# A change to a kernel

A Trainium2 kernel in Tile for eight cores. Each change is traced through the code before it is run; then its result is given, and at the end why.

## The inputs

From the reference program:

~~~python
kernel_name = 'mk_decoder_preln_d1_seqx_r2_d578eb'
~~~

The reference program's inputs, by name, type and shape, before any split over the cores:

~~~text
x: bfloat16 [8, 512, 512]
ctx_1024: bfloat16 [8, 512, 512]
L0_attn_W_attn: bfloat16 [512, 1536]
L0_attn_b_attn: bfloat16 [1536]
L0_attn_W_proj: bfloat16 [512, 512]
L0_attn_b_proj: bfloat16 [512]
L0_attn_q_gamma: bfloat16 [32]
L0_attn_q_beta: bfloat16 [32]
L0_attn_k_gamma: bfloat16 [32]
L0_attn_k_beta: bfloat16 [32]
L0_xattn_Wq: bfloat16 [512, 512]
L0_xattn_bq: bfloat16 [512]
L0_xattn_Wk: bfloat16 [512, 512]
L0_xattn_bk: bfloat16 [512]
L0_xattn_Wv: bfloat16 [512, 512]
L0_xattn_bv: bfloat16 [512]
L0_xattn_Wo: bfloat16 [512, 512]
L0_xattn_bo: bfloat16 [512]
L0_ffn_w_gate: bfloat16 [2048, 512]
L0_ffn_w_up: bfloat16 [2048, 512]
L0_ffn_w_down: bfloat16 [512, 2048]
~~~

## The kernel

This version passes the check below.

~~~python
import contextlib
import concourse.bass as bass
import concourse.tile as tile
from concourse import mybir
DT = mybir.dt
F32, BF16, FP16 = DT.float32, DT.bfloat16, DT.float16
ALU = mybir.AluOpType
AF = mybir.ActivationFunctionType
AX = mybir.AxisListType
MESH = ("core_a", "core_b", "hbm")
P, T, D, H, HD, INNER = 128, 512, 512, 16, 32, 2048
NT = T // P
NC = D // P
UH = 4
NU = NT * H // UH
UT = H // UH
NCH = 8
EPS = 1e-5
NEG = -1e30
CAUSAL = -1e9
SCALE = HD ** -0.5
GROUPS = [list(range(8))]
def input_shard_spec():
    return {
        "x": (MESH, None, None),
        "ctx_1024": (MESH, None, None),
        "L0_ffn_w_gate": (MESH, None),
        "L0_ffn_w_up": (MESH, None),
        "L0_ffn_w_down": (None, MESH),
    }
def kernel(tc, ins, outs):
    nc = tc.nc
    out = outs[0]
    V, S, G, PE = nc.vector, nc.scalar, nc.gpsimd, nc.tensor
    with contextlib.ExitStack() as es:
        cp = es.enter_context(tc.sbuf_pool(name="const", bufs=1))
        wp = es.enter_context(tc.sbuf_pool(name="work", bufs=2))
        sp = es.enter_context(tc.sbuf_pool(name="small", bufs=4))
        ps_a = es.enter_context(tc.psum_pool(name="ps_a", bufs=2))
        ps_b = es.enter_context(tc.psum_pool(name="ps_b", bufs=2))
        ps_d = es.enter_context(tc.psum_pool(name="ps_d", bufs=2))
        ps_o = es.enter_context(tc.psum_pool(name="ps_o", bufs=1))
        ps_m = es.enter_context(tc.psum_pool(name="ps_m", bufs=1))
        pro_stack = contextlib.ExitStack()
        pro = pro_stack.enter_context(tc.sbuf_pool(name="pro", bufs=1))
        wide = [False]
        turn = [0]
        def pm(shape, dtype=F32):
            if not wide[0]:
                return ps_m.tile(shape, dtype, name="m")
            turn[0] += 1
            pool, nm = ((ps_a, "a"), (ps_b, "b"), (ps_a, "a"), (ps_b, "b"), (ps_m, "m"))[turn[0] % 5]
            return pool.tile(shape, dtype, name=nm)
        x_sb = cp.tile([P, NT, D], BF16, name="x_sb")
        xr = ins["x"][0].rearrange("(t p) d -> p t d", p=P)
        nc.sync.dma_start(out=x_sb[:, 0:2], in_=xr[:, 0:2])
        wattn = pro.tile([P, NC, 3 * D], BF16, name="wattn")
        war = ins["L0_attn_W_attn"][:, :].rearrange("(c p) o -> p c o", p=P)
        for c in range(NC):
            nc.scalar.dma_start(out=wattn[:, c], in_=war[:, c])
        nc.sync.dma_start(out=x_sb[:, 2:4], in_=xr[:, 2:4])
        rvec = {}
        for n, w in (("L0_attn_b_attn", 3 * D), ("L0_attn_q_gamma", HD), ("L0_attn_q_beta", HD), ("L0_attn_k_gamma", HD),
                     ("L0_attn_k_beta", HD), ("L0_xattn_bk", D), ("L0_xattn_bv", D), ("L0_xattn_bq", D),
                     ("L0_attn_b_proj", D), ("L0_xattn_bo", D)):
            rvec[n] = cp.tile([1, w], BF16, name="row" + n)
        small = list(rvec)
        def load_rows(names):
            for n in names:
                nc.sync.dma_start(out=rvec[n][:], in_=ins[n][:].unsqueeze(0))
        load_rows(small[0:5])
        ctxT = pro.tile([P, NC, T], BF16, name="ctxT")
        nc.sync.dma_start_transpose(out=ctxT[:], in_=ins["ctx_1024"][0])
        wT = {}
        for n in ("Wk", "Wv", "Wq", "Wo"):
            wT[n] = (pro if n in ("Wk", "Wv") else cp).tile([P, NC, D], BF16, name="wT" + n)
        for n in ("Wk", "Wv"):
            nc.sync.dma_start_transpose(out=wT[n][:], in_=ins["L0_xattn_" + n][:, :])
        load_rows(small[5:])
        wproj = cp.tile([P, NC, D], BF16, name="wproj")
        nc.sync.dma_start(out=wproj[:], in_=ins["L0_attn_W_proj"][:, :].rearrange("(c p) o -> p c o", p=P))
        nc.sync.dma_start_transpose(out=wT["Wq"][:], in_=ins["L0_xattn_Wq"][:, :])
        wl = pro.tile([P, 3, 1024], BF16, name="wl")
        nc.sync.dma_start_transpose(out=wl[:, 0].rearrange("p (c o) -> p c o", c=NC), in_=ins["L0_ffn_w_gate"][:, :])
        nc.sync.dma_start_transpose(out=wl[:, 1].rearrange("p (c o) -> p c o", c=NC), in_=ins["L0_ffn_w_up"][:, :])
        nc.sync.dma_start_transpose(out=wl[:, 2].rearrange("p (c o) -> p c o", c=2), in_=ins["L0_ffn_w_down"][:, :])
        nc.sync.dma_start_transpose(out=wT["Wo"][:], in_=ins["L0_xattn_Wo"][:, :])
        def const(shape, dtype, name, value):
            t = cp.tile(shape, dtype, name=name)
            V.memset(t[:], value)
            return t
        neghalf = const([P, 1], F32, "neghalf", -0.5)
        eps_col = const([P, 1], F32, "eps_col", EPS)
        magic = const([P, 1], F32, "magic", -1536.0)
        ident = const([P, P], BF16, "ident", 0.0)
        G.affine_select(out=ident[:], in_=ident[:], compare_op=ALU.not_equal, fill=1.0, base=0, pattern=[[-1, P]], channel_multiplier=1)
        cmask = const([P, P], BF16, "cmask", 0.0)
        G.affine_select(out=cmask[:], in_=cmask[:], compare_op=ALU.is_ge, fill=CAUSAL, base=0, pattern=[[-1, P]], channel_multiplier=1)
        hmask = const([P, 4], F32, "hmask", 1.0)
        G.affine_select(out=hmask[:], in_=hmask[:], compare_op=ALU.is_ge, fill=0.0, base=0, pattern=[[-HD, 4]], channel_multiplier=1)
        G.affine_select(out=hmask[:], in_=hmask[:], compare_op=ALU.is_ge, fill=0.0, base=HD - 1, pattern=[[HD, 4]], channel_multiplier=-1)
        ones_row = const([1, P], BF16, "ones_row", 1.0)
        ones_bf = const([P, P], BF16, "ones_bf", 1.0)
        ones_f = const([P, P], F32, "ones_f", 1.0)
        blk = const([P, P], BF16, "blk", 1.0 / HD)
        V.tensor_tensor(blk[:].rearrange("p (a b) -> p a b", a=4), blk[:].rearrange("p (a b) -> p a b", a=4),
                        hmask[:].unsqueeze(2).to_broadcast([P, 4, HD]), ALU.mult)
        cen = cp.tile([P, P], BF16, name="cen")
        V.tensor_tensor(cen[:], ident[:], blk[:], ALU.subtract)
        ident16 = cp.tile([P, P], FP16, name="ident16")
        V.tensor_copy(ident16[:], ident[:])
        tgt = cp.tile([P, UH, 8], F32, name="tgt")
        for j in range(8):
            V.memset(tgt[:, :, j:j + 1], float(2 * (31 - j) - T - 1))
        def ln_stats(src):
            st = sp.tile([P, 6], F32, name="st")
            V.bn_stats(st[:], src)
            mv = sp.tile([P, 2], F32, name="mv")
            V.bn_aggr(mv[:], st[:])
            rs = sp.tile([P, 2], F32, name="rs")
            V.tensor_scalar(rs[:, 0:1], mv[:, 1:2], EPS, None, ALU.add)
            G.tensor_tensor(rs[:, 0:1], rs[:, 0:1], neghalf[:], ALU.pow)
            V.tensor_scalar(rs[:, 1:2], mv[:, 0:1], rs[:, 0:1], -1.0, ALU.mult, ALU.mult)
            return rs
        def transpose_tile(dst, src, n):
            for a in range(0, n, 4):
                pt = pm([P, 4, P], BF16)
                for c in range(4):
                    PE.transpose(pt[:, c], src[:, (a + c) * P:(a + c + 1) * P], ident[:])
                S.copy(dst[:, a:a + 4], pt[:])
        def transpose_q(dst, src, n):
            for a in range(0, n, 4):
                pt = pm([P, 4, P], FP16)
                for c in range(4):
                    PE.transpose(pt[:, c], src[:, (a + c) * P:(a + c + 1) * P], ident16[:])
                S.activation(dst[:, a:a + 4], pt[:], AF.Identity, bias=magic[:])
        wide[0] = True
        hT = pro.tile([P, NC, T], BF16, name="hT")
        for t in range(NT):
            rs = ln_stats(x_sb[:, t])
            h = wp.tile([P, D], BF16, name="h")
            S.activation(h[:], x_sb[:, t], AF.Identity, bias=rs[:, 1:2], scale=rs[:, 0:1])
            transpose_tile(hT[:, :, t * P:(t + 1) * P], h[:], NC)
        pc0 = ps_d.tile([P, 20], F32, name="d")
        def column(j, row):
            PE.matmul(pc0[:, j:j + 1], row, ones_row[0:1, 0:1], start=True, stop=True)
        for j in range(8):
            column(j, rvec["L0_attn_b_attn"][:, j * P:(j + 1) * P])
        for j, n in enumerate(("q_gamma", "q_beta", "k_gamma", "k_beta")):
            rep = cp.tile([1, 4, HD], BF16, name="rep" + n)
            V.tensor_copy(rep[:], rvec["L0_attn_" + n][:].unsqueeze(1).to_broadcast([1, 4, HD]))
            column(8 + j, rep[:].rearrange("p a b -> p (a b)"))
        for j in range(4):
            column(12 + j, rvec["L0_xattn_bk"][:, j * P:(j + 1) * P])
            column(16 + j, rvec["L0_xattn_bq"][:, j * P:(j + 1) * P])
        colf = cp.tile([P, 20], F32, name="colf")
        V.tensor_copy(colf[:], pc0[:])
        V.tensor_scalar(colf[:, 8:10], colf[:, 8:10], SCALE, None, ALU.mult)
        V.tensor_scalar(colf[:, 16:20], colf[:, 16:20], SCALE, None, ALU.mult)
        qT = cp.tile([P, 4, T], BF16, name="qT")
        kpad = cp.tile([P, H, T], BF16, name="kpad")
        for b in (0, 4, 1, 5, 2, 6, 3, 7):
            pq = pm([P, T])
            for c in range(NC):
                PE.matmul(pq[:], wattn[:, c, b * P:(b + 1) * P], hT[:, c], start=c == 0, stop=c == NC - 1)
            raw = pro.tile([P, T], BF16, name="qraw", bufs=2)
            V.tensor_scalar(raw[:], pq[:], colf[:, b:b + 1], None, ALU.add)
            pc = ps_d.tile([P, T], F32, name="d")
            PE.matmul(pc[:], cen[:], raw[:], start=True, stop=True)
            sq = pro.tile([P, T], BF16, name="sq", bufs=2)
            S.activation(sq[:], pc[:], AF.Square)
            pv = pm([P, T])
            PE.matmul(pv[:], blk[:], sq[:], start=True, stop=True)
            rstd = pro.tile([P, T], F32, name="rstd", bufs=2)
            S.activation(rstd[:], pv[:], AF.Abs_reciprocal_sqrt, bias=eps_col[:])
            j = 8 if b < 4 else 10
            qn = pro.tile([P, T], BF16, name="qn", bufs=2)
            V.scalar_tensor_tensor(qn[:], pc[:], colf[:, j:j + 1], rstd[:], ALU.mult, ALU.mult)
            if b < 4:
                V.tensor_scalar(qT[:, b], qn[:], colf[:, j + 1:j + 2], None, ALU.add)
            else:
                for r in range(4):
                    G.tensor_scalar(kpad[:, (b - 4) * 4 + r], qn[:], colf[:, j + 1:j + 2], hmask[:, r:r + 1], ALU.add, ALU.mult)
        vaug = cp.tile([P, NT, H, HD + 1], BF16, name="vaug")
        G.memset(vaug[:, :, :, HD:HD + 1], 1.0)
        for t in range(NT):
            pv = pm([P, D])
            for c in range(NC):
                PE.matmul(pv[:], hT[:, c, t * P:(t + 1) * P], wattn[:, c, 2 * D:], start=c == 0, stop=False)
            PE.matmul(pv[:], ones_row[:], rvec["L0_attn_b_attn"][:, 2 * D:], start=False, stop=True)
            S.copy(vaug[:, t, :, 0:HD], pv[:].rearrange("p (h d) -> p h d", h=H))
        xkpad = cp.tile([P, H, T], BF16, name="xkpad")
        xvaug = cp.tile([P, NT, H, HD + 1], BF16, name="xvaug")
        def context_kv():
            for b in range(4):
                pk = pm([P, T])
                for c in range(NC):
                    PE.matmul(pk[:], wT["Wk"][:, c, b * P:(b + 1) * P], ctxT[:, c], start=c == 0, stop=c == NC - 1)
                kt = pro.tile([P, T], BF16, name="qn", bufs=2)
                S.activation(kt[:], pk[:], AF.Identity, bias=colf[:, 12 + b:13 + b])
                for r in range(4):
                    V.tensor_scalar(xkpad[:, b * 4 + r], kt[:], hmask[:, r:r + 1], None, ALU.mult)
            G.memset(xvaug[:, :, :, HD:HD + 1], 1.0)
            for t in range(NT):
                pv = pm([P, D])
                for c in range(NC):
                    PE.matmul(pv[:], ctxT[:, c, t * P:(t + 1) * P], wT["Wv"][:, c], start=c == 0, stop=False)
                PE.matmul(pv[:], ones_row[:], rvec["L0_xattn_bv"][:], start=False, stop=True)
                S.copy(xvaug[:, t, :, 0:HD], pv[:].rearrange("p (h d) -> p h d", h=H))
        wscale = cp.tile([P, 9], F32, name="wscale")
        wall = cp.tile([P, 8, 3, 1024], BF16, name="wall")
        def ffn_weights():
            parts = cp.tile([P, 4], F32, name="wparts")
            V.memset(parts[:], 0.0)
            for wi in range(3):
                junk = pro.tile([P, 1024], BF16, name="junk")
                S.activation(junk[:], wl[:, wi], AF.Abs, accum_out=parts[:, wi:wi + 1])
            allp = cp.tile([P, 8, 4], F32, name="allp")
            with tc.collective(replica_groups=GROUPS, shared_outs=[allp[:]], sems=1) as cc:
                cc.remote_dma_broadcast_einops(allp[:], parts[:], remote_sem=cc.sems[0], repeat="R p f -> S p R f")
                cc.wait_inc(cc.sems[0], 16, acquire=[allp[:]])
            tot = cp.tile([P, 4], F32, name="wtot")
            V.tensor_reduce(tot[:], allp[:].rearrange("p r f -> p f r"), AX.X, ALU.add)
            pt = pm([P, 4])
            PE.matmul(pt[:, 0:3], ones_f[:], tot[:, 0:3], start=True, stop=True)
            V.tensor_scalar(wscale[:, 0:3], pt[:, 0:3], 1.0 / (D * INNER), 1e-5, ALU.mult, ALU.max)
            V.tensor_scalar(wscale[:, 3:6], wscale[:, 0:3], 0.5, None, ALU.mult)
            V.tensor_scalar(wscale[:, 6:9], wscale[:, 0:3], -0.5, None, ALU.mult)
            for wi in range(3):
                neg = pro.tile([P, 1024], BF16, name="junk")
                V.tensor_scalar(neg[:], wl[:, wi], wscale[:, 6 + wi:7 + wi], None, ALU.is_lt)
                V.scalar_tensor_tensor(wl[:, wi], wl[:, wi], wscale[:, 3 + wi:4 + wi], neg[:], ALU.is_gt, ALU.subtract)
            with tc.collective(replica_groups=GROUPS, shared_outs=[wall[:]], sems=1) as cc:
                cc.remote_dma_broadcast_einops(wall[:].rearrange("p r a b -> p r (a b)"), wl[:].rearrange("p a b -> p (a b)"),
                                               remote_sem=cc.sems[0], repeat="R p f -> S p R f")
                cc.wait_inc(cc.sems[0], 16, acquire=[wall[:]])
        x1s, xqs, x2s, osb, selfo = {}, {}, {}, {}, {}
        outr = out.rearrange("r (t p) d -> t p r d", p=P)
        obank = ps_o.tile([P, 3, UH, HD + 1], F32, name="obank")
        def normalize(o, o_ps):
            rec = sp.tile([P, UH, 1], F32, name="rec")
            V.reciprocal(rec[:], o_ps[:, :, HD:HD + 1])
            V.tensor_tensor(o, o_ps[:, :, 0:HD], rec[:].to_broadcast([P, UH, HD]), ALU.mult)
        def project(o, w, brow):
            oT = wp.tile([P, NC, P], BF16, name="oT")
            transpose_tile(oT[:], o[:].rearrange("p h d -> p (h d)"), NC)
            pp = pm([P, D])
            for c in range(NC):
                PE.matmul(pp[:], oT[:, c], w[:, c], start=c == 0, stop=False)
            PE.matmul(pp[:], ones_row[:], brow[:], start=False, stop=True)
            return pp
        def self_head(i, h):
            nk = i + 1
            if h == 0:
                selfo[i] = wp.tile([P, H, HD], BF16, name="o"), sp.tile([P, H], F32, name="mx")
            o, mx = selfo[i]
            if h % UH == 0:
                selfo["ps"] = obank[:, 0]
            s = ps_a.tile([P, T], F32, name="a")
            PE.matmul(s[:, 0:nk * P], qT[:, h // 4, i * P:nk * P], kpad[:, h, 0:nk * P], start=True, stop=False)
            PE.matmul(s[:, i * P:nk * P], ident[:], cmask[:], start=False, stop=True)
            V.tensor_reduce(mx[:, h:h + 1], s[:, 0:nk * P], AX.X, ALU.max)
            dg = wp.tile([P, P], BF16, name="dg", bufs=4)
            G.tensor_scalar(dg[:], ident[:], mx[:, h:h + 1], -1.0, ALU.mult, ALU.mult)
            st = ps_d.tile([P, 4, P], F32, name="d")
            for j in range(nk):
                PE.matmul(st[:, j], kpad[:, h, j * P:(j + 1) * P], qT[:, h // 4, i * P:nk * P], start=True, stop=False)
                PE.matmul(st[:, j], ones_bf[:], dg[:], start=False, stop=j != i)
                if j == i:
                    PE.matmul(st[:, j], cmask[:], ident[:], start=False, stop=True)
            pT = wp.tile([P, 4, P], BF16, name="pT", bufs=3)
            S.activation(pT[:, 0:nk], st[:, 0:nk], AF.Exp)
            for j in range(nk):
                PE.matmul(selfo["ps"][:, h % UH], pT[:, j], vaug[:, j, h], start=j == 0, stop=j == nk - 1)
            if h % UH == UH - 1:
                normalize(o[:, h - UH + 1:h + 1], selfo["ps"])
        def self_out(i):
            pp = project(selfo[i][0], wproj, rvec["L0_attn_b_proj"])
            x1 = wp.tile([P, D], F32, name="x1", bufs=4)
            V.tensor_tensor(x1[:], pp[:], x_sb[:, i], ALU.add)
            rs = ln_stats(x1[:])
            h2 = wp.tile([P, D], BF16, name="h")
            G.tensor_scalar(h2[:], x1[:], rs[:, 0:1], rs[:, 1:2], ALU.mult, ALU.add)
            h2T = wp.tile([P, NC, P], BF16, name="h2T")
            transpose_tile(h2T[:], h2[:], NC)
            xq = wp.tile([P, 4, P], BF16, name="xq", bufs=3)
            pq = pm([P, 4, P])
            for b in range(4):
                for c in range(NC):
                    PE.matmul(pq[:, b], wT["Wq"][:, c, b * P:(b + 1) * P], h2T[:, c], start=c == 0, stop=c == NC - 1)
            for b in range(4):
                S.activation(xq[:, b], pq[:, b], AF.Identity, bias=colf[:, 16 + b:17 + b], scale=SCALE)
            x1s[i], xqs[i] = x1, xq
        negs, y8s, thr, ops, cands, tops = {}, {}, {}, {}, {}, {}
        cnts = cp.tile([P, NU, UH], F32, name="cnts")
        def scores(pool, nm, u, k):
            h = (u % UT) * UH + k
            s = pool.tile([P, T], F32, name=nm)
            PE.matmul(s[:], xqs[u // UT][:, h // 4], xkpad[:, h], start=True, stop=True, skip_group_check=True)
            return s
        def cand(u, k):
            if k == 0:
                cands[u] = wp.tile([P, UH, NCH, 8], F32, name="cands")
                tops[u] = wp.tile([P, UH, 3, 8], F32, name="tops")
            s = scores(ps_a, "a", u, k)
            for c in range(NCH):
                V.max(cands[u][:, k, c], s[:, c * (T // NCH):(c + 1) * (T // NCH)])
            src = cands[u][:, k].rearrange("p c e -> p (c e)")
            for r in range(3):
                V.max(tops[u][:, k, r], src)
                if r < 2:
                    V.match_replace(src, tops[u][:, k, r], src, NEG)
            if k == UH - 1:
                negs[u] = wp.tile([P, UH, 3, 8], F32, name="negs", bufs=3)
                V.tensor_scalar(negs[u][:], tops[u][:], -1.0, None, ALU.mult)
        def below(u, k):
            if k == 0:
                y8s[u] = wp.tile([P, UH, 8], F32, name="y8")
            s = scores(ps_b, "b", u, k)
            sg = wp.tile([P, T], BF16, name="sgn", bufs=4)
            S.activation(sg[:], s[:], AF.Sign, bias=negs[u][:, k, 2, 7:8], accum_out=cnts[:, u, k:k + 1])
            pen = wp.tile([P, T], BF16, name="pen", bufs=4)
            G.tensor_scalar(pen[:], sg[:], 1.0, NEG, ALU.add, ALU.mult)
            PE.matmul(s[:], ident[:], pen[:], start=False, stop=True, skip_group_check=True)
            V.max(y8s[u][:, k], s[:])
            if k == UH - 1:
                oh = wp.tile([P, UH, 8], F32, name="oh")
                V.tensor_tensor(oh[:], cnts[:, u].unsqueeze(2).to_broadcast([P, UH, 8]), tgt[:], ALU.is_equal)
                V.tensor_tensor(oh[:], oh[:], y8s[u][:], ALU.mult)
                thr[u] = sp.tile([P, UH], F32, name="thr")
                V.tensor_reduce(thr[u][:], oh[:], AX.X, ALU.add)
        def attend(u, k):
            h = (u % UT) * UH + k
            i = u // UT
            if k == 0:
                ops[u] = obank[:, 1 + u % 2]
                if i not in osb:
                    osb[i] = wp.tile([P, H, HD], BF16, name="ox")
            s = scores(ps_b, "b", u, k)
            lack = wp.tile([P, T], BF16, name="sgn", bufs=4)
            S.activation(lack[:], s[:], AF.Relu, bias=thr[u][:, k:k + 1], scale=-1.0)
            pen = wp.tile([P, T], BF16, name="pen", bufs=4)
            G.tensor_scalar(pen[:], lack[:], NEG, negs[u][:, k, 0, 0:1], ALU.mult, ALU.add)
            st = ps_d.tile([P, 4, P], F32, name="d")
            for j in range(4):
                PE.matmul(st[:, j], xkpad[:, h, j * P:(j + 1) * P], xqs[i][:, h // 4], start=True, stop=False)
                PE.matmul(st[:, j], pen[:, j * P:(j + 1) * P], ident[:], start=False, stop=True)
            pT = wp.tile([P, 4, P], BF16, name="pT", bufs=3)
            S.activation(pT[:], st[:], AF.Exp)
            for j in range(4):
                PE.matmul(ops[u][:, k], pT[:, j], xvaug[:, j, h], start=j == 0, stop=j == 3)
            if k == UH - 1:
                normalize(osb[i][:, h - UH + 1:h + 1], ops[u])
        fst = {}
        def ffn_in(i):
            pp = project(osb[i], wT["Wo"], rvec["L0_xattn_bo"])
            x2 = fp.tile([P, D], F32, name="x2")
            V.tensor_tensor(x2[:], pp[:], x1s[i][:], ALU.add)
            rs = ln_stats(x2[:])
            h3 = fp.tile([P, D], F32, name="h3")
            G.tensor_scalar(h3[:], x2[:], rs[:, 0:1], rs[:, 1:2], ALU.mult, ALU.add)
            am = sp.tile([P, 4], F32, name="am")
            V.tensor_reduce(am[:, 0:1], h3[:], AX.X, ALU.max, apply_absolute_value=True)
            V.tensor_scalar(am[:, 0:1], am[:, 0:1], 1e-5, 1.0 / 127, ALU.max, ALU.mult)
            V.reciprocal(am[:, 1:2], am[:, 0:1])
            V.tensor_scalar(am[:, 2:3], wscale[:, 0:1], am[:, 0:1], 0.5, ALU.mult, ALU.mult)
            V.tensor_tensor(am[:, 3:4], wscale[:, 1:2], am[:, 0:1], ALU.mult)
            q16 = fp.tile([P, D], FP16, name="q16")
            G.tensor_scalar(q16[:], h3[:], am[:, 1:2], 1536.0, ALU.mult, ALU.add)
            qbT = fp.tile([P, NC, P], BF16, name="qbT")
            transpose_q(qbT[:], q16[:], NC)
            gu = fp.tile([P, INNER], F32, name="gu")
            fst[i] = x2, am, qbT, gu
        def ffn_gate(i, k):
            x2, am, qbT, gu = fst[i]
            pg = pm([P, 512])
            for c in range(NC):
                PE.matmul(pg[:], qbT[:, c], wall[:, 2 * k:2 * k + 2, 0, c * 256:(c + 1) * 256], start=c == 0, stop=c == NC - 1)
            th = fp.tile([P, 512], F32, name="th", bufs=2)
            S.activation(th[:], pg[:], AF.Tanh, scale=am[:, 2:3])
            sg = fp.tile([P, 512], F32, name="sg")
            V.scalar_tensor_tensor(sg[:], th[:], 1.0, pg[:], ALU.add, ALU.mult)
            pu = pm([P, 512])
            for c in range(NC):
                PE.matmul(pu[:], qbT[:, c], wall[:, 2 * k:2 * k + 2, 1, c * 256:(c + 1) * 256], start=c == 0, stop=c == NC - 1)
            V.scalar_tensor_tensor(gu[:, k * 512:(k + 1) * 512], pu[:], am[:, 3:4], sg[:], ALU.mult, ALU.mult)
        def ffn_out(i):
            x2, am, qbT, gu = fst[i]
            am2 = sp.tile([P, 5], F32, name="am2")
            V.tensor_reduce(am2[:, 0:1], gu[:], AX.X, ALU.max, apply_absolute_value=True)
            V.tensor_scalar(am2[:, 0:1], am2[:, 0:1], am[:, 2:3], 1e-5, ALU.mult, ALU.max)
            V.tensor_scalar(am2[:, 0:1], am2[:, 0:1], 1.0 / 127, None, ALU.mult)
            V.reciprocal(am2[:, 1:2], am2[:, 0:1])
            V.tensor_tensor(am2[:, 3:4], am2[:, 1:2], am[:, 2:3], ALU.mult)
            V.tensor_tensor(am2[:, 2:3], wscale[:, 2:3], am2[:, 0:1], ALU.mult)
            g16 = fp.tile([P, INNER], FP16, name="g16")
            V.tensor_scalar(g16[:], gu[:], am2[:, 3:4], 1536.0, ALU.mult, ALU.add)
            gqT = fp.tile([P, 16, P], BF16, name="gqT")
            transpose_q(gqT[:], g16[:], 16)
            pd = pm([P, D])
            for c in range(16):
                PE.matmul(pd[:], gqT[:, c], wall[:, c // 2, 2, (c % 2) * 512:(c % 2) * 512 + 512], start=c == 0, stop=c == 15)
            x3 = wp.tile([P, D], BF16, name="x3")
            V.scalar_tensor_tensor(x3[:], pd[:], am2[:, 2:3], x2[:], ALU.mult, ALU.add)
            gath = fp.tile([P, 8, D], BF16, name="gath")
            with tc.collective(replica_groups=GROUPS, shared_outs=[gath[:]], sems=1) as cc:
                cc.remote_dma_broadcast_einops(gath[:], x3[:], remote_sem=cc.sems[0], repeat="R p f -> S p R f")
                cc.wait_inc(cc.sems[0], 16, acquire=[gath[:]])
            nc.sync.dma_start(out=outr[i], in_=gath[:])
        for h in range(H):
            self_head(0, h)
        self_out(0)
        context_kv()
        ffn_weights()
        wide[0] = False
        pro_stack.close()
        fp = es.enter_context(tc.sbuf_pool(name="ffn", bufs=1))
        for step in range(-1, NU + 1):
            si, sq_ = (step + 1) // UT + 1, (step + 1) % UT
            for k in range(UH):
                if 0 <= step < NU:
                    below(step, k)
                if step + 1 < NU:
                    cand(step + 1, k)
                if step - 1 >= 0:
                    attend(step - 1, k)
                if si < NT:
                    self_head(si, sq_ * UH + k)
            if si < NT and sq_ == UT - 1:
                self_out(si)
            fi, fq = (step - 1) // UT, (step - 1) % UT
            if step >= 1 and fq == UT - 1:
                if step == NU:
                    wide[0] = True
                    ffn_in(fi)
                    for k in range(4):
                        ffn_gate(fi, k)
                    ffn_out(fi)
                else:
                    ffn_in(fi)
            elif step >= UT + 1:
                fi -= 1
                if fq < 2:
                    ffn_gate(fi, 2 * fq)
                    ffn_gate(fi, 2 * fq + 1)
                else:
                    ffn_out(fi)
~~~

## The check

Each version is built for the chip and then run in the instruction-level simulator with its race detector on. The run must end, and the outputs must be finite and agree with the reference within bounds. A version can fail by a data race, a semaphore race, a deadlock, NaN or inf, wrong values, a read of memory that it has not written, or a refusal by the build. The simulator fills memory that was never written with NaN and refuses most reads of bytes that still belong to an earlier tile. Tile gives a tile its slot at its first write; tiles of one tag take their slots in the order in which the code first writes them, while other ready work may be reordered; a deadlock over slots is found when the kernel is built. The race detector takes semaphore waits and drains, with what follows from them, as order. Queue order serves between TensorE's matmuls and transposes, except in the row-tile case below; on another engine it does not order a compute instruction's write after an earlier compute instruction's read, whatever the distance. It also counts as data races, when nothing orders them, two engines on one PSUM bank and 32-partition quadrant, reads included; two matmuls from different row tiles of one tiling mode into one bank and quadrant; and two Pool instructions in which different Q7 cores both read or both write the same 16 partitions, the cores being counted from each operand's start partition. A wait on an engine's compute instruction covers its earlier compute instructions. Most reads of SBUF or PSUM bytes last written under another tensor's name are refused, padding included.

## Change 1, to the kernel above

~~~diff
--- before.py
+++ after.py
@@ -36,11 +36,12 @@
         cp = es.enter_context(tc.sbuf_pool(name="const", bufs=1))
         wp = es.enter_context(tc.sbuf_pool(name="work", bufs=2))
         sp = es.enter_context(tc.sbuf_pool(name="small", bufs=4))
-        ps_a = es.enter_context(tc.psum_pool(name="ps_a", bufs=2))
-        ps_b = es.enter_context(tc.psum_pool(name="ps_b", bufs=2))
+        ps_a = es.enter_context(tc.psum_pool(name="ps_a", bufs=1))
+        ps_b = es.enter_context(tc.psum_pool(name="ps_b", bufs=1))
+        ps_e = es.enter_context(tc.psum_pool(name="ps_e", bufs=1))
         ps_d = es.enter_context(tc.psum_pool(name="ps_d", bufs=2))
         ps_o = es.enter_context(tc.psum_pool(name="ps_o", bufs=1))
-        ps_m = es.enter_context(tc.psum_pool(name="ps_m", bufs=1))
+        ps_m = es.enter_context(tc.psum_pool(name="ps_m", bufs=2))
         pro_stack = contextlib.ExitStack()
         pro = pro_stack.enter_context(tc.sbuf_pool(name="pro", bufs=1))
         wide = [False]
@@ -49,7 +50,7 @@
             if not wide[0]:
                 return ps_m.tile(shape, dtype, name="m")
             turn[0] += 1
-            pool, nm = ((ps_a, "a"), (ps_b, "b"), (ps_a, "a"), (ps_b, "b"), (ps_m, "m"))[turn[0] % 5]
+            pool, nm = ((ps_a, "a"), (ps_b, "b"), (ps_m, "m"), (ps_e, "e"), (ps_m, "m"))[turn[0] % 5]
             return pool.tile(shape, dtype, name=nm)
         x_sb = cp.tile([P, NT, D], BF16, name="x_sb")
         xr = ins["x"][0].rearrange("(t p) d -> p t d", p=P)
@@ -241,124 +242,163 @@
             rec = sp.tile([P, UH, 1], F32, name="rec")
             V.reciprocal(rec[:], o_ps[:, :, HD:HD + 1])
             V.tensor_tensor(o, o_ps[:, :, 0:HD], rec[:].to_broadcast([P, UH, HD]), ALU.mult)
-        def project(o, w, brow):
-            oT = wp.tile([P, NC, P], BF16, name="oT")
-            transpose_tile(oT[:], o[:].rearrange("p h d -> p (h d)"), NC)
+        ov = {}
+        def out_transpose(key, o):
+            ov[key] = wp.tile([P, NC, P], BF16, name="oT")
+            transpose_tile(ov[key][:], o[:].rearrange("p h d -> p (h d)"), NC)
+        def out_project(key, w, brow):
             pp = pm([P, D])
             for c in range(NC):
-                PE.matmul(pp[:], oT[:, c], w[:, c], start=c == 0, stop=False)
+                PE.matmul(pp[:], ov[key][:, c], w[:, c], start=c == 0, stop=False)
             PE.matmul(pp[:], ones_row[:], brow[:], start=False, stop=True)
-            return pp
-        def self_head(i, h):
+            ov[key] = pp
+        def ln_mean_var(src):
+            st = sp.tile([P, 6], F32, name="st")
+            V.bn_stats(st[:], src)
+            mv = sp.tile([P, 2], F32, name="mv")
+            V.bn_aggr(mv[:], st[:])
+            rs = sp.tile([P, 2], F32, name="rs")
+            V.tensor_scalar(rs[:, 0:1], mv[:, 1:2], EPS, None, ALU.add)
+            G.tensor_tensor(rs[:, 0:1], rs[:, 0:1], neghalf[:], ALU.pow)
+            return mv, rs
+        def ln_apply(dst, src, mv, rs):
+            V.tensor_scalar(rs[:, 1:2], mv[:, 0:1], rs[:, 0:1], -1.0, ALU.mult, ALU.mult)
+            G.tensor_scalar(dst, src, rs[:, 0:1], rs[:, 1:2], ALU.mult, ALU.add)
+        sv = {}
+        def self_max(i, h):
             nk = i + 1
             if h == 0:
                 selfo[i] = wp.tile([P, H, HD], BF16, name="o"), sp.tile([P, H], F32, name="mx")
-            o, mx = selfo[i]
-            if h % UH == 0:
-                selfo["ps"] = obank[:, 0]
-            s = ps_a.tile([P, T], F32, name="a")
+            mx = selfo[i][1]
+            s = ps_e.tile([P, T], F32, name="e")
             PE.matmul(s[:, 0:nk * P], qT[:, h // 4, i * P:nk * P], kpad[:, h, 0:nk * P], start=True, stop=False)
             PE.matmul(s[:, i * P:nk * P], ident[:], cmask[:], start=False, stop=True)
             V.tensor_reduce(mx[:, h:h + 1], s[:, 0:nk * P], AX.X, ALU.max)
             dg = wp.tile([P, P], BF16, name="dg", bufs=4)
             G.tensor_scalar(dg[:], ident[:], mx[:, h:h + 1], -1.0, ALU.mult, ALU.mult)
+            sv[i, h] = dg
+        def self_exp(i, h):
+            nk = i + 1
+            dg = sv[i, h]
             st = ps_d.tile([P, 4, P], F32, name="d")
             for j in range(nk):
                 PE.matmul(st[:, j], kpad[:, h, j * P:(j + 1) * P], qT[:, h // 4, i * P:nk * P], start=True, stop=False)
                 PE.matmul(st[:, j], ones_bf[:], dg[:], start=False, stop=j != i)
                 if j == i:
                     PE.matmul(st[:, j], cmask[:], ident[:], start=False, stop=True)
-            pT = wp.tile([P, 4, P], BF16, name="pT", bufs=3)
+            pT = wp.tile([P, 4, P], BF16, name="pTs", bufs=3)
             S.activation(pT[:, 0:nk], st[:, 0:nk], AF.Exp)
-            for j in range(nk):
-                PE.matmul(selfo["ps"][:, h % UH], pT[:, j], vaug[:, j, h], start=j == 0, stop=j == nk - 1)
+            sv[i, h] = pT
+        def self_pv(i, h):
+            pT = sv.pop((i, h))
+            for j in range(i + 1):
+                PE.matmul(obank[:, 0, h % UH], pT[:, j], vaug[:, j, h], start=j == 0, stop=j == i)
+        def self_norm(i, h):
             if h % UH == UH - 1:
-                normalize(o[:, h - UH + 1:h + 1], selfo["ps"])
-        def self_out(i):
-            pp = project(selfo[i][0], wproj, rvec["L0_attn_b_proj"])
+                normalize(selfo[i][0][:, h - UH + 1:h + 1], obank[:, 0])
+        def self_ln(i):
             x1 = wp.tile([P, D], F32, name="x1", bufs=4)
-            V.tensor_tensor(x1[:], pp[:], x_sb[:, i], ALU.add)
-            rs = ln_stats(x1[:])
+            V.tensor_tensor(x1[:], ov["s", i][:], x_sb[:, i], ALU.add)
+            x1s[i] = x1
+            sv[i] = ln_mean_var(x1[:])
+        def self_ln2(i):
             h2 = wp.tile([P, D], BF16, name="h")
-            G.tensor_scalar(h2[:], x1[:], rs[:, 0:1], rs[:, 1:2], ALU.mult, ALU.add)
+            ln_apply(h2[:], x1s[i][:], *sv[i])
+            sv[i] = h2
+        def self_ln3(i):
             h2T = wp.tile([P, NC, P], BF16, name="h2T")
-            transpose_tile(h2T[:], h2[:], NC)
+            transpose_tile(h2T[:], sv[i][:], NC)
+            sv[i] = h2T
+        def self_q(i):
             xq = wp.tile([P, 4, P], BF16, name="xq", bufs=3)
             pq = pm([P, 4, P])
             for b in range(4):
                 for c in range(NC):
-                    PE.matmul(pq[:, b], wT["Wq"][:, c, b * P:(b + 1) * P], h2T[:, c], start=c == 0, stop=c == NC - 1)
+                    PE.matmul(pq[:, b], wT["Wq"][:, c, b * P:(b + 1) * P], sv[i][:, c], start=c == 0, stop=c == NC - 1)
             for b in range(4):
                 S.activation(xq[:, b], pq[:, b], AF.Identity, bias=colf[:, 16 + b:17 + b], scale=SCALE)
-            x1s[i], xqs[i] = x1, xq
-        negs, y8s, thr, ops, cands, tops = {}, {}, {}, {}, {}, {}
-        cnts = cp.tile([P, NU, UH], F32, name="cnts")
-        def scores(pool, nm, u, k):
-            h = (u % UT) * UH + k
+            xqs[i] = xq
+        def self_steps(i):
+            return [lambda: out_transpose(("s", i), selfo[i][0]), lambda: out_project(("s", i), wproj, rvec["L0_attn_b_proj"]),
+                    lambda: self_ln(i), lambda: self_ln2(i), lambda: self_ln3(i), lambda: self_q(i)]
+        negs, y8s, thr, cands, tops, cv = {}, {}, {}, {}, {}, {}
+        cnts = cp.tile([P, NT * H], F32, name="cnts")
+        def scores(pool, nm, n):
             s = pool.tile([P, T], F32, name=nm)
-            PE.matmul(s[:], xqs[u // UT][:, h // 4], xkpad[:, h], start=True, stop=True, skip_group_check=True)
-            return s
-        def cand(u, k):
+            PE.matmul(s[:], xqs[n // H][:, n % H // 4], xkpad[:, n % H], start=True, stop=True, skip_group_check=True)
+            cv[nm, n] = s
+        def cand(n):
+            u, k = n // UH, n % UH
             if k == 0:
-                cands[u] = wp.tile([P, UH, NCH, 8], F32, name="cands")
-                tops[u] = wp.tile([P, UH, 3, 8], F32, name="tops")
-            s = scores(ps_a, "a", u, k)
+                tops[u] = fp.tile([P, UH, 3, 8], F32, name="tops", bufs=2)
+            cd = fp.tile([P, NCH * 8], F32, name="cands", bufs=3)
+            s = cv.pop(("a", n))
             for c in range(NCH):
-                V.max(cands[u][:, k, c], s[:, c * (T // NCH):(c + 1) * (T // NCH)])
-            src = cands[u][:, k].rearrange("p c e -> p (c e)")
+                V.max(cd[:, c * 8:(c + 1) * 8], s[:, c * (T // NCH):(c + 1) * (T // NCH)])
             for r in range(3):
-                V.max(tops[u][:, k, r], src)
+                V.max(tops[u][:, k, r], cd[:])
                 if r < 2:
-                    V.match_replace(src, tops[u][:, k, r], src, NEG)
+                    V.match_replace(cd[:], tops[u][:, k, r], cd[:], NEG)
             if k == UH - 1:
-                negs[u] = wp.tile([P, UH, 3, 8], F32, name="negs", bufs=3)
+                negs[u] = fp.tile([P, UH, 3, 8], F32, name="negs", bufs=4)
                 V.tensor_scalar(negs[u][:], tops[u][:], -1.0, None, ALU.mult)
-        def below(u, k):
+        def below_sign(n):
+            sg = fp.tile([P, T], BF16, name="sgn", bufs=3)
+            S.activation(sg[:], cv["b", n][:], AF.Sign, bias=negs[n // UH][:, n % UH, 2, 7:8], accum_out=cnts[:, n:n + 1])
+            pen = fp.tile([P, T], BF16, name="pen", bufs=3)
+            G.tensor_scalar(pen[:], sg[:], 1.0, NEG, ALU.add, ALU.mult)
+            cv["pen", n] = pen
+        def below_mask(n):
+            PE.matmul(cv["b", n][:], ident[:], cv.pop(("pen", n))[:], start=False, stop=True, skip_group_check=True)
+        def below_max(n):
+            u, k = n // UH, n % UH
             if k == 0:
-                y8s[u] = wp.tile([P, UH, 8], F32, name="y8")
-            s = scores(ps_b, "b", u, k)
-            sg = wp.tile([P, T], BF16, name="sgn", bufs=4)
-            S.activation(sg[:], s[:], AF.Sign, bias=negs[u][:, k, 2, 7:8], accum_out=cnts[:, u, k:k + 1])
-            pen = wp.tile([P, T], BF16, name="pen", bufs=4)
-            G.tensor_scalar(pen[:], sg[:], 1.0, NEG, ALU.add, ALU.mult)
-            PE.matmul(s[:], ident[:], pen[:], start=False, stop=True, skip_group_check=True)
-            V.max(y8s[u][:, k], s[:])
+                y8s[u] = fp.tile([P, UH, 8], F32, name="y8", bufs=2)
+            V.max(y8s[u][:, k], cv.pop(("b", n))[:])
             if k == UH - 1:
                 oh = wp.tile([P, UH, 8], F32, name="oh")
-                V.tensor_tensor(oh[:], cnts[:, u].unsqueeze(2).to_broadcast([P, UH, 8]), tgt[:], ALU.is_equal)
+                V.tensor_tensor(oh[:], cnts[:, u * UH:(u + 1) * UH].unsqueeze(2).to_broadcast([P, UH, 8]), tgt[:], ALU.is_equal)
                 V.tensor_tensor(oh[:], oh[:], y8s[u][:], ALU.mult)
                 thr[u] = sp.tile([P, UH], F32, name="thr")
                 V.tensor_reduce(thr[u][:], oh[:], AX.X, ALU.add)
-        def attend(u, k):
-            h = (u % UT) * UH + k
-            i = u // UT
-            if k == 0:
-                ops[u] = obank[:, 1 + u % 2]
-                if i not in osb:
-                    osb[i] = wp.tile([P, H, HD], BF16, name="ox")
-            s = scores(ps_b, "b", u, k)
-            lack = wp.tile([P, T], BF16, name="sgn", bufs=4)
-            S.activation(lack[:], s[:], AF.Relu, bias=thr[u][:, k:k + 1], scale=-1.0)
-            pen = wp.tile([P, T], BF16, name="pen", bufs=4)
+        def attend_mask(n):
+            u, k = n // UH, n % UH
+            lack = fp.tile([P, T], BF16, name="lack", bufs=3)
+            S.activation(lack[:], cv.pop(("e", n))[:], AF.Relu, bias=thr[u][:, k:k + 1], scale=-1.0)
+            pen = fp.tile([P, T], BF16, name="pen2", bufs=3)
             G.tensor_scalar(pen[:], lack[:], NEG, negs[u][:, k, 0, 0:1], ALU.mult, ALU.add)
+            cv["pen2", n] = pen
+        def attend_exp(n):
+            h = n % H
+            pen = cv.pop(("pen2", n))
             st = ps_d.tile([P, 4, P], F32, name="d")
             for j in range(4):
-                PE.matmul(st[:, j], xkpad[:, h, j * P:(j + 1) * P], xqs[i][:, h // 4], start=True, stop=False)
+                PE.matmul(st[:, j], xkpad[:, h, j * P:(j + 1) * P], xqs[n // H][:, h // 4], start=True, stop=False)
                 PE.matmul(st[:, j], pen[:, j * P:(j + 1) * P], ident[:], start=False, stop=True)
-            pT = wp.tile([P, 4, P], BF16, name="pT", bufs=3)
+            pT = fp.tile([P, 4, P], BF16, name="pT", bufs=3)
             S.activation(pT[:], st[:], AF.Exp)
+            cv["pT", n] = pT
+        def attend_pv(n):
+            pT = cv.pop(("pT", n))
             for j in range(4):
-                PE.matmul(ops[u][:, k], pT[:, j], xvaug[:, j, h], start=j == 0, stop=j == 3)
-            if k == UH - 1:
-                normalize(osb[i][:, h - UH + 1:h + 1], ops[u])
+                PE.matmul(obank[:, 1 + n // UH % 2, n % UH], pT[:, j], xvaug[:, j, n % H], start=j == 0, stop=j == 3)
+        def attend_norm(n):
+            i, h = n // H, n % H
+            if h == 0:
+                osb[i] = wp.tile([P, H, HD], BF16, name="ox")
+            if n % UH == UH - 1:
+                normalize(osb[i][:, h - UH + 1:h + 1], obank[:, 1 + n // UH % 2])
         fst = {}
-        def ffn_in(i):
-            pp = project(osb[i], wT["Wo"], rvec["L0_xattn_bo"])
-            x2 = fp.tile([P, D], F32, name="x2")
-            V.tensor_tensor(x2[:], pp[:], x1s[i][:], ALU.add)
-            rs = ln_stats(x2[:])
+        def ffn_ln(i):
+            x2 = fp.tile([P, D], F32, name="x2", bufs=2)
+            V.tensor_tensor(x2[:], ov["x", i][:], x1s[i][:], ALU.add)
+            fst[i] = [x2, ln_mean_var(x2[:])]
+        def ffn_ln2(i):
             h3 = fp.tile([P, D], F32, name="h3")
-            G.tensor_scalar(h3[:], x2[:], rs[:, 0:1], rs[:, 1:2], ALU.mult, ALU.add)
+            ln_apply(h3[:], fst[i][0][:], *fst[i][1])
+            fst[i][1] = h3
+        def ffn_quant(i):
+            h3 = fst[i][1]
             am = sp.tile([P, 4], F32, name="am")
             V.tensor_reduce(am[:, 0:1], h3[:], AX.X, ALU.max, apply_absolute_value=True)
             V.tensor_scalar(am[:, 0:1], am[:, 0:1], 1e-5, 1.0 / 127, ALU.max, ALU.mult)
@@ -367,27 +407,37 @@
             V.tensor_tensor(am[:, 3:4], wscale[:, 1:2], am[:, 0:1], ALU.mult)
             q16 = fp.tile([P, D], FP16, name="q16")
             G.tensor_scalar(q16[:], h3[:], am[:, 1:2], 1536.0, ALU.mult, ALU.add)
+            fst[i][1] = am
+            fst[i].append(q16)
+        def ffn_transpose(i):
             qbT = fp.tile([P, NC, P], BF16, name="qbT")
-            transpose_q(qbT[:], q16[:], NC)
-            gu = fp.tile([P, INNER], F32, name="gu")
-            fst[i] = x2, am, qbT, gu
-        def ffn_gate(i, k):
-            x2, am, qbT, gu = fst[i]
+            transpose_q(qbT[:], fst[i][2][:], NC)
+            fst[i][2] = qbT
+            fst[i].append(fp.tile([P, INNER], F32, name="gu"))
+            fst[i].append(sp.tile([P, 4], F32, name="gmax"))
+        def ffn_mm(i, k):
+            am, qbT = fst[i][1:3]
             pg = pm([P, 512])
             for c in range(NC):
                 PE.matmul(pg[:], qbT[:, c], wall[:, 2 * k:2 * k + 2, 0, c * 256:(c + 1) * 256], start=c == 0, stop=c == NC - 1)
-            th = fp.tile([P, 512], F32, name="th", bufs=2)
+            th = fp.tile([P, 512], F32, name="th")
             S.activation(th[:], pg[:], AF.Tanh, scale=am[:, 2:3])
-            sg = fp.tile([P, 512], F32, name="sg")
-            V.scalar_tensor_tensor(sg[:], th[:], 1.0, pg[:], ALU.add, ALU.mult)
             pu = pm([P, 512])
             for c in range(NC):
                 PE.matmul(pu[:], qbT[:, c], wall[:, 2 * k:2 * k + 2, 1, c * 256:(c + 1) * 256], start=c == 0, stop=c == NC - 1)
-            V.scalar_tensor_tensor(gu[:, k * 512:(k + 1) * 512], pu[:], am[:, 3:4], sg[:], ALU.mult, ALU.mult)
-        def ffn_out(i):
-            x2, am, qbT, gu = fst[i]
+            fst[i, k] = pg, th, pu
+        def ffn_glu(i, k):
+            pg, th, pu = fst.pop((i, k))
+            am, gu, gmax = fst[i][1], fst[i][3], fst[i][4]
+            sl = gu[:, k * 512:(k + 1) * 512]
+            sg = fp.tile([P, 512], F32, name="sg")
+            V.scalar_tensor_tensor(sg[:], th[:], 1.0, pg[:], ALU.add, ALU.mult)
+            V.scalar_tensor_tensor(sl, pu[:], am[:, 3:4], sg[:], ALU.mult, ALU.mult)
+            V.tensor_reduce(gmax[:, k:k + 1], sl, AX.X, ALU.max, apply_absolute_value=True)
+        def ffn_quant2(i):
+            am, gu, gmax = fst[i][1], fst[i][3], fst[i][4]
             am2 = sp.tile([P, 5], F32, name="am2")
-            V.tensor_reduce(am2[:, 0:1], gu[:], AX.X, ALU.max, apply_absolute_value=True)
+            V.tensor_reduce(am2[:, 0:1], gmax[:], AX.X, ALU.max)
             V.tensor_scalar(am2[:, 0:1], am2[:, 0:1], am[:, 2:3], 1e-5, ALU.mult, ALU.max)
             V.tensor_scalar(am2[:, 0:1], am2[:, 0:1], 1.0 / 127, None, ALU.mult)
             V.reciprocal(am2[:, 1:2], am2[:, 0:1])
@@ -395,53 +445,86 @@
             V.tensor_tensor(am2[:, 2:3], wscale[:, 2:3], am2[:, 0:1], ALU.mult)
             g16 = fp.tile([P, INNER], FP16, name="g16")
             V.tensor_scalar(g16[:], gu[:], am2[:, 3:4], 1536.0, ALU.mult, ALU.add)
-            gqT = fp.tile([P, 16, P], BF16, name="gqT")
-            transpose_q(gqT[:], g16[:], 16)
-            pd = pm([P, D])
-            for c in range(16):
+            fst[i][1] = am2
+            fst[i][2] = g16
+            fst[i][3] = fp.tile([P, 16, P], BF16, name="gqT")
+        def ffn_transpose2(i, a):
+            transpose_q(fst[i][3][:, a:a + 8], fst[i][2][:, a * P:(a + 8) * P], 8)
+        def ffn_down(i, a):
+            if a == 0:
+                fst[i][4] = pm([P, D])
+            pd, gqT = fst[i][4], fst[i][3]
+            for c in range(a, a + 8):
                 PE.matmul(pd[:], gqT[:, c], wall[:, c // 2, 2, (c % 2) * 512:(c % 2) * 512 + 512], start=c == 0, stop=c == 15)
+        def ffn_res(i):
             x3 = wp.tile([P, D], BF16, name="x3")
-            V.scalar_tensor_tensor(x3[:], pd[:], am2[:, 2:3], x2[:], ALU.mult, ALU.add)
+            V.scalar_tensor_tensor(x3[:], fst[i][4][:], fst[i][1][:, 2:3], fst[i][0][:], ALU.mult, ALU.add)
+            fst[i] = x3
+        def ffn_gather(i):
             gath = fp.tile([P, 8, D], BF16, name="gath")
             with tc.collective(replica_groups=GROUPS, shared_outs=[gath[:]], sems=1) as cc:
-                cc.remote_dma_broadcast_einops(gath[:], x3[:], remote_sem=cc.sems[0], repeat="R p f -> S p R f")
+                cc.remote_dma_broadcast_einops(gath[:], fst[i][:], remote_sem=cc.sems[0], repeat="R p f -> S p R f")
                 cc.wait_inc(cc.sems[0], 16, acquire=[gath[:]])
             nc.sync.dma_start(out=outr[i], in_=gath[:])
+        def ffn_steps(i):
+            r = [(0, 50, lambda: out_transpose(("x", i), osb[i])), (1, 50, lambda: out_project(("x", i), wT["Wo"], rvec["L0_xattn_bo"])),
+                 (2, 35, lambda: ffn_ln(i)), (3, 35, lambda: ffn_ln2(i)), (4, 35, lambda: ffn_quant(i)), (5, 50, lambda: ffn_transpose(i))]
+            for k in range(4):
+                r.append((6 + k, 50, lambda k=k: ffn_mm(i, k)))
+                r.append((7 + k, 35, lambda k=k: ffn_glu(i, k)))
+            r += [(11, 35, lambda: ffn_quant2(i)), (12, 50, lambda: ffn_transpose2(i, 0)), (13, 50, lambda: ffn_transpose2(i, 8)),
+                  (14, 50, lambda: ffn_down(i, 0)), (15, 50, lambda: ffn_down(i, 8)), (16, 35, lambda: ffn_res(i)), (17, 60, lambda: ffn_gather(i))]
+            return r
         for h in range(H):
-            self_head(0, h)
-        self_out(0)
+            self_max(0, h)
+            self_exp(0, h)
+            self_pv(0, h)
+            self_norm(0, h)
+        for f in self_steps(0):
+            f()
         context_kv()
         ffn_weights()
         wide[0] = False
         pro_stack.close()
         fp = es.enter_context(tc.sbuf_pool(name="ffn", bufs=1))
-        for step in range(-1, NU + 1):
-            si, sq_ = (step + 1) // UT + 1, (step + 1) % UT
-            for k in range(UH):
-                if 0 <= step < NU:
-                    below(step, k)
-                if step + 1 < NU:
-                    cand(step + 1, k)
-                if step - 1 >= 0:
-                    attend(step - 1, k)
-                if si < NT:
-                    self_head(si, sq_ * UH + k)
-            if si < NT and sq_ == UT - 1:
-                self_out(si)
-            fi, fq = (step - 1) // UT, (step - 1) % UT
-            if step >= 1 and fq == UT - 1:
-                if step == NU:
-                    wide[0] = True
-                    ffn_in(fi)
-                    for k in range(4):
-                        ffn_gate(fi, k)
-                    ffn_out(fi)
-                else:
-                    ffn_in(fi)
-            elif step >= UT + 1:
-                fi -= 1
-                if fq < 2:
-                    ffn_gate(fi, 2 * fq)
-                    ffn_gate(fi, 2 * fq + 1)
-                else:
-                    ffn_out(fi)
+        N = NT * H
+        LB, LA = 4, 9
+        NS = N + LA + 3
+        ev = [[] for _ in range(NS + 40)]
+        def at(slot, order, f):
+            ev[slot].append((order, len(ev[slot]), f))
+        scores(ps_a, "a", 0)
+        for n in range(N):
+            if n + 1 < N:
+                at(n, 46, lambda n=n: scores(ps_a, "a", n + 1))
+            at(n, 20, lambda n=n: cand(n))
+            at(n + LB, 32, lambda n=n: scores(ps_b, "b", n))
+            at(n + LB, 33, lambda n=n: below_sign(n))
+            at(n + LB + 1, 10, lambda n=n: below_mask(n))
+            at(n + LB + 1, 11, lambda n=n: below_max(n))
+            at(n + LA, 14, lambda n=n: scores(ps_e, "e", n))
+            at(n + LA, 15, lambda n=n: attend_mask(n))
+            at(n + LA + 1, 30, lambda n=n: attend_exp(n))
+            at(n + LA + 2, 44, lambda n=n: attend_pv(n))
+            at(n + LA + 2, 48, lambda n=n: attend_norm(n))
+        start = {}
+        for h in range(H):
+            start[1, h], start[2, h], start[3, h] = h // 3, 6 + h, 22 + h
+        for (i, h), t in start.items():
+            at(t, 36, lambda i=i, h=h: self_max(i, h))
+            at(t + 1, 40, lambda i=i, h=h: self_exp(i, h))
+            at(t + 2, 38, lambda i=i, h=h: self_pv(i, h))
+            at(t + 2, 38, lambda i=i, h=h: self_norm(i, h))
+            if h == H - 1:
+                for j, f in enumerate(self_steps(i)):
+                    at(t + 3 + j, 35 if j in (2, 3) else 51, f)
+        for i in range(NT - 1):
+            for t, order, f in ffn_steps(i):
+                at(min(H * i + H - 1 + LA + 3 + t, NS - 1), order, f)
+        with tc.manual_schedule(engines={mybir.EngineType.PE, mybir.EngineType.Activation, mybir.EngineType.DVE, mybir.EngineType.Pool}):
+            for slot in range(NS):
+                for order, _, f in sorted(ev[slot], key=lambda e: e[:2]):
+                    f()
+        wide[0] = True
+        for _, _, f in ffn_steps(NT - 1):
+            f()
~~~

### Trace

1. The hunks, in order.
 - Pools: `ps_a` and `ps_b` go to one buffer, `ps_e` is new with one, `ps_m` gets two.
 - `pm` rotates over b, m, e, m, a while wide.
 - `project` splits into `out_transpose`/`out_project`; layer norm splits into `ln_mean_var`/`ln_apply`.
 - `self_head` splits into `self_max`, `self_exp`, `self_pv`, `self_norm`, with tag "pTs" for its probabilities.
 - `cand`, `below` and `attend` split per head index n, with tags moved to `fp`.
 - The FFN splits into steps, with a new `gmax` tile.
 - The main loop becomes slot lists `ev`, emitted inside `tc.manual_schedule`.

2. PSUM banks: a 1, b 1, e 1, d 2, o 1, m 2, total 8. The Trainium skill's PSUM page gives 8 banks per partition, so the space is exact. `obank` holds 3*4*33*4 = 1584 bytes, inside 2 KiB.

3. SBUF, in bytes per partition, small tiles rounded to 32.
 - `cp`: x_sb 4096, rows 8448, Wq and Wo 8192, wproj 4096, three columns 96, masks and identities 2336, tgt 128, reps 1024, colf 96, qT 4096, kpad 16384, vaug 4224, xkpad 16384, xvaug 4224, wscale 64, wall 49152, parts/allp/tot 192, cnts 256. Sum 123488.
 - `wp`: h, o, oT, h2T, ox, x3 at 2048 each, dg 1024, pTs 3072, x1 8192, xq 3072, oh 256. Sum 27904.
 - `sp`: 320*4 = 1280.
 - `fp`: cands/tops/negs/y8 3328, five tags at 3072, x2 4096, h3 2048, q16 and qbT 2048, gu 8192, th and sg 4096, g16 and gqT 8192, gath 8192. Sum 55552.
 
 The total is 208224. The SBUF page leaves about 208 KiB, so about 4,600 bytes remain. `pro` (47104) is smaller than `fp` and closed first.

4. Are values produced before use? For n = 4u..4u+3, `cand(4u+3)` writes `negs[u]` at slot 4u+3, order 20; `below_sign(4u)` reads at 4u+4. `below_max(4u+3)` writes `thr[u]` at 4u+8, order 11; `attend_mask(4u)` reads at 4u+9. For u=0 that is 3, 4, 8, 9; for u=15 it is 63, 64, 68, 69. Order is respected.

5. Queries: `self_steps(1)` run in slots 8 to 13, and `scores(a,16)` is at slot 15, order 46. `self_steps(2)` end at 29, needed at 31. `self_steps(3)` end at 45, needed at 47. All `xqs` entries exist in time.

6. Single-buffer score banks: `scores(a,n+1)` at order 46 follows `cand(n)` at order 20. `scores(b,n)` at slot n+4, order 32, follows `below_max(n-1)` at order 11. In `ps_e`, `scores(e)` 14 and `attend_mask` 15 precede `self_max` 36, each evacuated at once. The mask matmul with `start=False` finds bits set by its own score matmul, since nothing else enters that bank between.

7. Is a `ps_m` pair ever exceeded? `ffn_mm` holds pg and pu from order 50 to the next slot's order 35. Its slots are 33–36, 49–52 and 65–68. The self steps with order 51 use slots 8, 9, 12, 13, 24, 25, 28, 29, 40, 41, 44, 45, which are disjoint. In slot 41, `ffn_down(0,0)` holds pd and `out_project(("s",3))` holds pp; pp is read at slot 42, pd at 43, and no third tile enters before. At slots 28 and 44 one pp is held beside one short transpose. Two buffers suffice.

8. SBUF rotations. "pTs": in slot 2, order 38 reads heads 0–2 before order 40 writes 3–5, so three buffers hold. "pT": attend n+1 is written at n+11, order 30, before n is read at order 44; two live of three. `th` with one buffer: `ffn_glu(k)` at order 35 precedes `ffn_mm(k+1)` at 50. `gu` of the next i starts at slot 50, after `ffn_quant2(0)` at 38.

9. Does `dg`, bufs=4, close a cycle? For i=1, `h // 3` puts three heads in a slot. Slot 0 writes dg 0, 1, 2. Slot 1 at order 36 writes dg 3, 4, 5, while `self_exp(1,0..2)`, the readers of 0–2, are at order 40. So dg 4 needs a buffer whose reader is emitted later.
 Per engine: Pool stops at dg 4. PE still has the score matmuls of heads 4 and 5, which need only the DVE reductions of heads 3 and 4 to free `ps_e`, and then `self_exp(1,0)`, which needs dg 0. None of these needs dg 4. Freed, Pool continues.

10. The same in later slots: slot 3, dg 10 waits for exp 6 at order 40; between lie pv 3–5 and norm 3 on PE and DVE, with no Pool work. Slot 4, dg 13 waits for exp 9, with pv 6–8 and norm 7 between, and pen at order 33 already issued. Slot 5 has only head 15, waiting for exp 11 of slot 4. If order is kept per engine, no cycle exists. It would become one only if the manual block orders the engines against each other; the `engines` set suggests queues, but the printed lines do not prove it.

11. `obank`: could a `start=True` clear another group's bits? The PSUM page says it clears a whole bank's bits in the written quadrants. Each `self_pv` and `attend_pv` loop is emitted contiguously on PE, so no group stays open across another. DVE reads the same bank in `normalize`; Tile serializes same-bank pairs of engines, so no collision arises.

12. FFN values: the fst list becomes [x2, am, qbT, gu, gmax], then am2, g16, gqT and pd replace entries after their last readers. `gmax` gets all four columns in `ffn_glu` at steps 7–10 before `ffn_quant2` at 11; a maximum of absolute maxima equals the old value. `pd` accumulates over two calls, with start at c=0 and stop at c=15, in its own bank. Per-step lambdas bind i and k correctly.

13. Ends: NS is 76; `attend_norm(63)` is at 74. For i=2 the gather is clipped to 75, order 60, after `ffn_res` at order 35. The last FFN runs after the block in list order. The gather's Pool work is emitted in one order on every core, so the cores meet.

14. Weighing: values, banks and lifetimes close. The riskiest access is the `dg` write of head 4 in slot 1, closed by PE reaching `self_exp(1,0)` without Pool. The remaining doubt is a slot deadlock there, then the margin of about 4,600 bytes. The forecast is a pass.

Verdict before the run: it passes the check (chance of passing: 69 in 100).

### Result

The version passed the check.

## Why change 1 passed

A near version deadlocked:

~~~text
concourse.bass_interp.DeadlockException: Deadlock detected!
Tile pTs_1026 (needed by I-1027, InstActivation from kernel.py::290) is waiting for a slot of tag 'pTs' (without tag= or offset=, a tile's tag is its name) of pool 'work' (bufs=3); all of that tag's slots are held by pTs_968, pTs_976, pTs_984.
Tile d_1036 (needed by I-1037, InstMatmult from kernel.py::285) is waiting for a slot of tag 'd' (without tag= or offset=, a tile's tag is its name) of pool 'ps_d' (bufs=2); all of that tag's slots are held by d_1020, d_1028.
If the tiles on a line above must be live at the same time, raise bufs= for their tag or give some of them another tag.
[cut]
~~~

From that version to this one:

~~~diff
--- before.py
+++ after.py
@@ -514,6 +514,6 @@
             at(t, 36, lambda i=i, h=h: self_max(i, h))
             at(t + 1, 40, lambda i=i, h=h: self_exp(i, h))
-            at(t + 2, 45, lambda i=i, h=h: self_pv(i, h))
-            at(t + 2, 49, lambda i=i, h=h: self_norm(i, h))
+            at(t + 2, 38, lambda i=i, h=h: self_pv(i, h))
+            at(t + 2, 38, lambda i=i, h=h: self_norm(i, h))
             if h == H - 1:
                 for j, f in enumerate(self_steps(i)):
~~~

The pass holds because `self_pv` stands at order 38, before `self_exp` at 40. For `i=1`, `h // 3` puts three heads in a slot. In slot 2, pv 0–2 are emitted first and free the three "pTs" buffers; the Exps of heads 3–5 then take them.

The near version had pv at 45, after those Exps. Its message fits: Exp I-1027 waits for "pTs", held by three tiles, likely heads 0–2. `d_1036`, likely head 5's `st`, waits for `ps_d`, held by `d_1020` and `d_1028`, whose Exps are stuck. The pv matmuls that would free "pTs" lie behind `d_1036` on PE, so the wait closes a cycle. The slot rule is from the check: a slot is given at first write, and tiles of one tag are first written in code order. That PE does not move the ready pv matmuls ahead of `d_1036` inside `tc.manual_schedule` is shown by the deadlock itself. Tile found it while building, so nothing reached a chip.

The same lines matter for `obank[:, 0]`. At 38 each `self_norm` follows its own `self_pv`, so norm 3 reads before pv 4 writes column 0 in slot 3. At 45 and 49, pv 4 and 5 would precede norm 3 and replace heads 0 and 1 (not run).

The trace in hindsight. Step 8 decided it: "in slot 2, order 38 reads heads 0–2 before order 40 writes 3–5, so three buffers hold", which is the protection the near version lacked. Step 14 nevertheless called `dg` the riskiest access. Steps 9 and 10 recount: dg 4 waits for exp 0, dg 10 for exp 6, dg 13 for exp 9, each reachable by PE without Pool. Step 10 left open how the manual block orders engines; the pass settles that no cycle arises there. Step 3's 208224 bytes also recount, and the build accepted them. Step 11 covered clearing of bits but did not test norm 3 against pv 4 in slot 3; the pv, norm interleaving at order 38 closes it.

To carry over. When a software pipeline is emitted in a fixed per-engine order, check for each tag that the consumers freeing its buffers are emitted before the batch that refills them, or can be reached without the engine that waits for the buffer (as with `dg` here), counting how many tiles one slot writes. Also check that a shared accumulator is read before the next group's first write.
